# A change to a kernel

A Trainium2 kernel in raw Bass. Each change is traced through the code before it is run; then its result is given, and at the end why.

## The inputs

The reference program's inputs, by name, type and shape:

~~~text
L0_attn_X: float32 [32, 256, 128]
L0_attn_Wq: float32 [128, 1024]
L0_attn_bq: float32 [1024]
L0_attn_Wk: float32 [128, 1024]
L0_attn_Wv: float32 [128, 1024]
L0_attn_Wproj: float32 [1024, 128]
L0_attn_bproj: float32 [128]
L0_attn_Wr: float32 [128, 160]
L0_attn_br: float32 [160]
L0_attn_b_nd: float32 [10, 128]
L0_ffn_router_w: float32 [8, 128]
L0_ffn_w1: float32 [8, 512, 128]
L0_ffn_b1: float32 [8, 512]
L0_ffn_w2: float32 [8, 128, 512]
L0_ffn_b2: float32 [8, 128]
~~~

## The kernel

This version passes the check below. Parts that the changes do not touch are left out, as marked.

~~~python
from contextlib import ExitStack
import concourse.bass as bass
from concourse import mybir
ALU = mybir.AluOpType
ACT = mybir.ActivationFunctionType
AX_X = mybir.AxisListType.X
F32 = mybir.dt.float32
F32R = mybir.dt.float32r
U32 = mybir.dt.uint32
I32 = mybir.dt.int32
P = 128
BANK = 512
# ... lines 13 to 22 left out
def build(nc, X, Wq, bq, Wk, Wv, Wproj, bproj, Wr, br, b_nd, router_w, w1, b1, w2, b2, out):
    B, T, E = X.shape
# ... lines 25 to 27 left out
    NX, FF, _ = w1.shape
# ... lines 29 to 31 left out
    FC = FF // P
    BLOCKS = B * T // BANK
    PER = BANK // P
    TOP = 2
    ROWS = BANK // 2
    RT = ROWS // P
    STEPS = B * T // ROWS
    PLACES = (TOP * B * T - NX) // ROWS + NX
    SURE = TOP * B * T // ROWS
# ... lines 41 to 50 left out
    assert E == P and WIN == P and T == 2 * P and 2 * DQ == P and FC == 4 and NX == 8 and H == 16 and B == 32
    ctx = ExitStack()
    with ctx:
# ... lines 54 to 77 left out
        owner = sb("owner", [1, PLACES + 1], U32)
# ... lines 79 to 81 left out
        ROW2, RAW1 = FF + E, FF + FC
# ... lines 83 to 85 left out
        w2_raw = sb("w2_raw", [P, NX, FF])
# ... lines 87 to 122 left out
        w2b = sb("w2b", [P, WEIGHTS, ROW2])
        placed = sb("placed", [P, ROWS_AHEAD, RT, E])
        w1b = sb("w1b", [P, 2, 2 * FF], F32R)
        b1b = sb("b1b", [P, 2, FC])
# ... lines 127 to 132 left out
        hid = sb("hid", [P, 2, FC, ROWS])
# ... lines 134 to 137 left out
        w1raw = sb("w1raw", [P, WEIGHTS, RAW1])
# ... lines 139 to 143 left out
        w_raw = sb("w_raw", [P, 2, FF])
        lgT_at = top[0]
        w_turned = sb("w_turned", [P, 2, FF])
# ... lines 147 to 149 left out
        top[0] = weights_at + 4 * 2 * ROW2
        w2t = sb("w2t", [P, NX, FF])
# ... lines 152 to 158 left out
        b1T = sb("b1T", [P, NX * FC])
        rank = sb("rank", [P, NX])
        numi = sb("numi", [P, PLACES], I32)
        assert top[0] <= weights_at + 4 * 2 * ROW2
# ... lines 163 to 179 left out
        owner_f = sb("owner_f", [1, PLACES])
        num = sb("num", [P, PLACES])
# ... lines 182 to 184 left out
        past = sb("past", [1, PLACES, NX])
# ... lines 186 to 207 left out
        b1_r = sb("b1_r", [NX * FC, P])
# ... lines 209 to 221 left out
        x_place = nc.dram_tensor("x_place", [PLACES * ROWS + ROWS, E], F32)
        y_place = nc.dram_tensor("y_place", [PLACES * ROWS, E], F32)
        w1_d = nc.dram_tensor("w1_d", [NX, P, RAW1], F32)
        w2_d = nc.dram_tensor("w2_d", [NX, P, ROW2], F32)
# ... lines 226 to 263 left out
        w2_made = sem("w2_made")
        w2_put = sem("w2_put")
# ... lines 266 to 273 left out
        biases_put = sem("biases_put")
# ... lines 275 to 383 left out
                engine.wait_ge(w_made, k + 1)
            else:
                engine.wait_ge(counts_taken, 1)
        block = ctx.enter_context(nc.Block())
        @block.sync
        def _(sp):
            x_v = X.rearrange("b (u p) e -> p (b u) e", p=P)
            def load_x(q):
                sp.dma_start(acc[:, 16 * q:16 * q + 16, :], x_v[:, 16 * q:16 * q + 16, :]).then_inc(x_in[q], 16)
            sp.dma_start(rw_r[:, :], router_w).then_inc(small_in, 16)
            sp.dma_start(b_r[:, :], b_nd).then_inc(small_in, 16)
            sp.dma_start(b1_r[:, :], b1.rearrange("e (c f) -> (e c) f", c=FC)).then_inc(small_in, 16)
            load_x(0)
            sp.dma_start(br_row[:, :], br.partition_broadcast(1)).then_inc(wr_in, 16)
            sp.dma_start(wr_r[:, :], Wr).then_inc(wr_in, 16)
            load_x(1)
            sp.dma_start(bq_row[:, :], bq.partition_broadcast(1)).then_inc(wq_in, 16)
            sp.dma_start(wqk_r[:, 0, :], Wq).then_inc(wq_in, 16)
            load_x(2)
            load_x(3)
            sp.dma_start(wqk_r[:, 1, :], Wk).then_inc(wk_in, 16)
            sp.dma_start(wv_r[:, :], Wv).then_inc(wv_in, 16)
            sp.wait_ge(fill_made, 1)
            sp.dma_start(skew_rows(0, 0, H, P, P, ROW),
                         fill[:, :].unsqueeze(1).broadcast_to([P, H, P])).then_inc(filled, 16)
            def write_unit(i, g, t):
                sp.wait_ge(g_made[2 * g + t], i + 1)
                wait_from(sp, skew_in[2 * g + t], i * 16)
                src = gst[:, 2 * (g % 2) + t, :].rearrange("p (h j) -> p h j", h=PER)
                sp.dma_start(skew_rows(t, PER * g, PER, 0, P, ROW), src).then_inc(skew_out[t], 16)
                if t == 1:
                    sp.dma_start(skew_rows(t, PER * g, PER, P, P, ROW), src).then_inc(skew_out[t], 16)
            def read_unit(i, g, t):
                sp.wait_ge(skew_out[t], (i * GROUPS + g + 1) * 16 * (t + 1))
                wait_from(sp, logit_made, i * PAIRS + 2 * (g + 1) - PAIRS)
                dst, src = extra[:, PER * g:PER * g + PER, t * P:(t + 1) * P], skew_rows(t, PER * g, PER, P - 1, P, ROW - 1)
                sp.dma_start(dst, src).then_inc(skew_in[2 * g + t], 16)
            def positions(i, units):
                for n, (g, t) in enumerate(units):
                    write_unit(i, g, t)
                    if n > 0:
                        read_unit(i, *units[n - 1])
                read_unit(i, *units[-1])
            def spread_weights(seq):
                par = seq % 2
                sp.wait_ge(r_low, seq + 1)
                for u in range(2 * GROUPS):
                    wait_from(sp, g_made[u], seq - 1)
                for s, part in enumerate((r_hi, r_hi, r_lo)):
                    for a in range(2):
                        sp.dma_start(rT[par][s * PER * NB:(s + 1) * PER * NB, :, a, :].bitcast(F32),
                                     part[a * PER * NB:(a + 1) * PER * NB, :].bitcast(F32).rearrange("p (k q) -> p k q", q=T)
                                     ).then_inc(r_in[par], 16)
            out_v = out.rearrange("b (u p) e -> p (b u) e", p=P)
            def store(n):
                sp.wait_ge(added, 2 * TOP * (n + 1))
                sp.wait_ge(attn_added, QUADS * (2 * n + 2))
                sp.dma_start(out_v[:, PER * n:PER * n + PER, :], acc[:, PER * n:PER * n + PER, :]).then_inc(out_done, 16)
            zeros = zero[:, :].unsqueeze(1).broadcast_to([P, RT, E])
            zero_v = x_place[:, :].rearrange("(n p r) e -> n p r e", p=P, r=RT)
            def zero_block(n):
                sp.dma_start(zero_v[n, :, :, :], zeros).then_inc(zeroed, 16)
            def zero_pads(experts_of):
                sp.wait_ge(owner_made, 1)
                for e in experts_of:
                    row = sp.value_load(pad_row[0:1, e:e + 1], min_val=0, max_val=PLACES * ROWS)
                    sp.dma_start(x_place[bass.ds(row, ROWS), :].rearrange("(p r) e -> p r e", r=RT), zeros).then_inc(zeroed, 16)
            def fetch_rows(n):
                wait_from(sp, spread[n % XR], n // XR * 128)
                sp.dma_start(xrow[:, n % XR, :, :], x_v[:, PER * n:PER * n + PER, :]).then_inc(xrow_in[n % XR], 16)
            def load_turn(e):
                if e >= 2:
                    sp.wait_ge(misc_psum, TURN_UNIT[e - 2] + 1)
                sp.dma_start(w_raw[:, e % 2, :].rearrange("f (c h) -> f c h", c=FC),
                             w1[e, :, :].rearrange("(c f) h -> f c h", c=FC)).then_inc(w_in[e % 2], 16)
            def store_turn(e):
                sp.wait_ge(w_made, e + 1)
                sp.dma_start(w1_d[e, :, 0:FF], w_turned[:, e % 2, :]).then_inc(w_out[e % 2], 16)
            def others(q):
                if q - 1 in TURN_AT:
# ... lines 464 to 474 stand in the diff
                    if block_at[n] + 4 == q:
                        store(n)
            def sequence(i, more=True):
                others(4 * i)
                write_unit(i, *POSITIONS_OWN[0])
                write_unit(i, *POSITIONS_OWN[1])
                if more:
                    spread_weights(i + 1)
                read_unit(i, *POSITIONS_OWN[0])
                read_unit(i, *POSITIONS_OWN[1])
                others(4 * i + 1)
                if i == HALF - 1:
                    first_rows(1)
                positions(i, POSITIONS_OWN[2:])
                others(4 * i + 2)
                if i == HALF - 1:
                    first_rows(2)
                if more:
                    positions(i + 1, POSITIONS_AHEAD[:2])
                    others(4 * i + 3)
                    if i == HALF - 1:
                        first_rows(3)
                    positions(i + 1, POSITIONS_AHEAD[2:])
                else:
                    others(4 * i + 3)
            spread_weights(0)
# ... lines 501 to 519 stand in the diff
                g = b % WEIGHTS
                wait_from(sp, w1_low, b - WEIGHTS + 1)
                e = expert[b] = sp.value_load(owner[0:1, b:b + 1], min_val=0, max_val=NX - 1)
                sp.dma_start(w1raw[:, g, :], w1_d[bass.ds(e, 1), :, :].rearrange("a p c -> p (a c)")
                             ).then_inc(w1raw_in[g], 16)
            def second_weights(b):
                g = b % WEIGHTS
                wait_from(sp, y_made, b - WEIGHTS + 1)
                sp.dma_start(w2b[:, g, :], w2_d[bass.ds(expert[b], 1), :, :].rearrange("a p c -> p (a c)")
                             ).then_inc(w2b_in[g], 16)
            xp_v = x_place[:, :].rearrange("(u p) e -> p u e", p=P)
            yp_v = y_place[:, :].rearrange("(u p) e -> p u e", p=P)
            def block_rows(b, v):
                wait_from(sp, xb_psum, b - (ROWS_AHEAD - 1))
                sp.dma_start(placed[:, v, 0:RT, :], xp_v[:, RT * b:RT * b + RT, :]).then_inc(rows_in[v], 16)
            def block_out(b, u):
                sp.wait_ge(y_made, b + 1)
                sp.dma_start(yp_v[:, RT * b:RT * b + RT, :], yrow[:, u, :, :]).then_inc(y_out[u], 16)
            def experts(b, u, v):
                if b + WEIGHTS < PLACES:
                    first_weights(b + WEIGHTS)
                if b + 3 < PLACES:
                    block_rows(b + 3, (v + 3) % ROWS_AHEAD)
                if b + 1 < PLACES:
                    second_weights(b + 1)
                if b > 0:
                    block_out(b - 1, 1 - u)
            def first_rows(d):
                if d == 1:
# ... lines 549 to 555 stand in the diff
                    block_rows(0, 0)
                elif d == 2:
                    first_weights(1)
                    block_rows(1, 1)
                else:
                    second_weights(0)
                    first_weights(2)
                    block_rows(2, 2)
            for i in range(HALF):
                sequence(i)
            for b in range(PLACES):
                experts(b, b % 2, b % ROWS_AHEAD)
            block_out(PLACES - 1, (PLACES - 1) % 2)
            for i in range(HALF, B):
                sequence(i, i + 1 < B)
            for n in range(BLOCKS):
                if block_at[n] + 4 >= DS:
                    store(n)
            sp.wait_ge(out_done, 16 * BLOCKS)
        XN_DVE = (5, 6, 8, 9, 11, 12, 14, 15)
        def xn_ready(engine, k):
            dve_blocks = sum(1 for b in XN_DVE if b <= k)
            if k in XN_DVE:
                engine.wait_ge(xn_dve, dve_blocks)
            else:
                engine.wait_ge(xn_pool, k + 1 - dve_blocks)
        @block.gpsimd
        def _(pool):
            nc.gpsimd.memset(ident[:, :], 0.0).then_inc(const_made, 1)
            nc.gpsimd.memset(flip[:, :], 0.0).then_inc(const_made, 1)
            nc.gpsimd.memset(ones[:, :], 1.0).then_inc(const_made, 1)
            nc.gpsimd.memset(minus[:, :], -1.0).then_inc(const_made, 1)
            pool.wait_ge(const_made, 4)
            nc.gpsimd.affine_select(out=ident[:, :], in_=ident[:, :], compare_op=ALU.not_equal, fill=1.0, base=0,
                                    pattern=[[-1, P]], channel_multiplier=1).then_inc(const_made, 1)
            nc.gpsimd.affine_select(out=flip[:, :], in_=flip[:, :], compare_op=ALU.not_equal, fill=1.0, base=1 - P,
                                    pattern=[[1, P]], channel_multiplier=1).then_inc(const_made, 1)
            nc.gpsimd.memset(rwT[:, :], 0.0).then_inc(rwT_zero, 1)
            nc.gpsimd.memset(fill[:, :], -NEG).then_inc(fill_made, 1)
            for t in (pick_hi, pick_lo):
                nc.gpsimd.memset(t[:, :, :], 0.0).then_inc(pick_zero, 1)
            nc.gpsimd.memset(group[:, :, :, :], 0.0).then_inc(pick_zero, 1)
            pool.wait_ge(pick_zero, 3)
            nc.gpsimd.affine_select(out=pick_hi[:, :, :], in_=pick_hi[:, :, :], compare_op=ALU.not_equal, fill=1.0, base=0,
                                    pattern=[[0, RS // NB], [-1, NB]], channel_multiplier=1).then_inc(pick_zero, 1)
            nc.gpsimd.affine_select(out=pick_lo[:, :, :], in_=pick_lo[:, :, :], compare_op=ALU.not_equal, fill=1.0, base=0,
                                    pattern=[[0, RS // NB], [-1, NB]], channel_multiplier=1).then_inc(pick_zero, 1)
            nc.gpsimd.affine_select(out=group[:, :, :, :], in_=group[:, :, :, :], compare_op=ALU.not_equal, fill=1.0, base=0,
                                    pattern=[[0, 3], [-1, PER], [0, NB]], channel_multiplier=1).then_inc(pick_made, 1)
            pool.wait_ge(pick_zero, 5)
            nc.gpsimd.memset(pick_hi[:, PER:2 * PER, :], 0.0).then_inc(pick_made, 1)
            nc.gpsimd.memset(pick_lo[:, 0:PER, :], 0.0).then_inc(pick_made, 1)
            nc.gpsimd.memset(pick_lo[:, 2 * PER:, :], 0.0).then_inc(pick_made, 1)
            nc.gpsimd.memset(zero[:, :], 0.0).then_inc(zero_made, 1)
            nc.gpsimd.memset(one[:, :], 1.0).then_inc(mask_made, 1)
            nc.gpsimd.memset(upto[:, :], 1.0).then_inc(mask_made, 1)
            nc.gpsimd.memset(keep[:, :], 1.0).then_inc(mask_made, 1)
            pool.wait_ge(mask_made, 3)
            nc.gpsimd.affine_select(out=upto[:, :], in_=upto[:, :], compare_op=ALU.is_ge, fill=0.0, base=0,
                                    pattern=[[-1, P]], channel_multiplier=1).then_inc(mask_made, 1)
            nc.gpsimd.affine_select(out=keep[:, P:2 * P], in_=keep[:, P:2 * P], compare_op=ALU.is_gt, fill=0.0, base=0,
                                    pattern=[[-1, P]], channel_multiplier=1).then_inc(mask_made, 1)
            nc.gpsimd.affine_select(out=keep[:, 2 * P:], in_=keep[:, 2 * P:], compare_op=ALU.is_ge, fill=0.0, base=0,
                                    pattern=[[1, P]], channel_multiplier=-1).then_inc(mask_made, 1)
            for e in range(NX):
                nc.gpsimd.memset(rank[:, e:e + 1], float(NX - e)).then_inc(scan_const, 1)
            nc.gpsimd.iota(numi[:, :], [[1, PLACES]], base=0, channel_multiplier=0).then_inc(scan_const, 1)
            nc.gpsimd.affine_select(out=lower[:, :], in_=ones[:, :], compare_op=ALU.is_gt, fill=0.0, base=0,
                                    pattern=[[1, P]], channel_multiplier=-1).then_inc(scan_const, 1)
            def norm_block(k):
                wait_from(pool, xnT_psum, k - 2)
                for n in range(PER):
                    ins = nc.gpsimd.tensor_scalar(xn[:, k % 3, n, :], acc[:, PER * k + n, :],
                                                  mean[:, PER * k + n:PER * k + n + 1],
                                                  rstd[:, PER * k + n:PER * k + n + 1],
                                                  ALU.subtract, ALU.mult)
                ins.then_inc(xn_pool, 1)
            def split_q(i, par):
                nc.gpsimd.tensor_tensor(xq[:, :], xnT[:, i * T:i * T + T], one[:, :].broadcast_to([P, T]),
                                        ALU.add).then_inc(xq_plain, 1)
# ... lines 636 to 673 left out
            def spread_row(m):
                n, tile, k = m // (PER * TOP), m // TOP, m % TOP
                if m == 0:
                    pool.wait_ge(route, 2)
                    pool.wait_ge(zeroed, (PLACES - SURE + NX) * 16)
# ... lines 679 to 682 left out
            def fetch_row(m):
                n, t, k = m // (PER * TOP), m // TOP % PER, m % TOP
                if m == 0:
                    pool.wait_ge(y_out[0], (PLACES + 1) // 2 * 16)
                    pool.wait_ge(y_out[1], PLACES // 2 * 16)
# ... lines 688 to 719 left out
            def split_weights(b, u):
                g = b % WEIGHTS
                pool.wait_ge(w1raw_in[g], 16 * (b // WEIGHTS + 1))
                wait_from(pool, hid_made, (b - 1) * FC)
                nc.gpsimd.tensor_copy(b1b[:, u, :], w1raw[:, g, FF:RAW1])
                nc.gpsimd.tensor_copy(w1b[:, u, 0:FF], w1raw[:, g, 0:FF]).then_inc(w1_high, 1)
                pool.wait_ge(w1_high, b + 1)
                nc.gpsimd.tensor_tensor(w1b[:, u, FF:2 * FF], w1raw[:, g, 0:FF], w1b[:, u, 0:FF].bitcast(F32),
                                        ALU.subtract).then_inc(w1_low, 1)
            for i in range(B):
                if i == HALF:
                    for b in range(PLACES):
# ... lines 732 to 735 left out
        def _(act):
            for n, (dst, rows, cols) in enumerate(((rwT, P, NX), (bT, P, NB), (b1T, P, NX * FC))):
# ... lines 738 to 753 left out
            def turned_w2(e):
                act.wait_ge(w2_psum, e + 1)
                nc.scalar.copy(w2t[:, e, :], ps[:, W2_BANK[e % 2], :]).then_inc(w2_made, 1)
# ... lines 757 to 833 left out
            def experts(b, u):
                if b + 1 < PLACES:
# ... lines 836 to 838 left out
                for c in range(FC):
# ... lines 840 to 842 left out
                    act.wait_ge(hid_psum, b * FC + c + 1)
                    nc.scalar.activation(hid[:, u, c, :], ps[:, H_BANK[c], 0:ROWS], ACT.Gelu,
                                         bias=b1b[:, u, c:c + 1]).then_inc(hid_made, 1)
            def high_part(b, u):
                act.wait_ge(xb_psum, b + 1)
                wait_from(act, hid_psum, (b - 1) * FC)
# ... lines 849 to 872 left out
            for i in range(B):
                if i == HALF:
                    high_part(0, 0)
                    for b in range(PLACES):
# ... lines 877 to 880 left out
        def _(dve):
# ... lines 882 to 896 left out
                link(nc.vector.tensor_tensor(std[:, s], mean_e, mean_o, ALU.subtract))
                link(nc.vector.scalar_tensor_tensor(out=std[:, s], in0=std[:, s], scalar=0.25, in1=std[:, s],
                                                    op0=ALU.mult, op1=ALU.mult))
                link(nc.vector.tensor_tensor(var[:, s], dev_e, dev_o, ALU.add))
                link(nc.vector.scalar_tensor_tensor(out=var[:, s], in0=var[:, s], scalar=1.0 / E, in1=std[:, s],
                                                    op0=ALU.mult, op1=ALU.add))
                nc.vector.tensor_scalar(var[:, s], var[:, s], EPS, None, ALU.add).then_inc(var_ready, 1)
            def inverse_deviations(n, lo, hi):
                dve.wait_ge(std_ready, n + 1)
                nc.vector.reciprocal(rstd[:, lo:hi], std[:, lo:hi]).then_inc(rstd_ready, 1)
            def centre(dst, bank, cols, made):
                nc.vector.scalar_tensor_tensor(out=dst, in0=ps[:, bank, 0:cols], scalar=-1.0 / E, in1=dst,
                                               op0=ALU.mult, op1=ALU.add).then_inc(made, 1)
            take_stats(0)
            dve.wait_ge(stats_made, 1)
            variances(0, 16)
            dve.wait_ge(mean_psum, 1)
            centre(wr_r[:, :], WR_MEAN_BANK, H * NB, wr_centred)
            dve.wait_ge(wr_centred, 1)
            nc.vector.tensor_copy(wr_hi[:, :], wr_r[:, :]).then_inc(wr_split, 1)
            dve.wait_ge(small_made, 4)
            nc.vector.tensor_copy(brev_hi[:, :], brev[:, :]).then_inc(brev_split, 1)
            dve.wait_ge(wr_split, 1)
            nc.vector.tensor_tensor(wr_lo[:, :], wr_r[:, :], wr_hi[:, :].bitcast(F32), ALU.subtract).then_inc(wr_split, 1)
            dve.wait_ge(brev_split, 1)
            nc.vector.tensor_tensor(brev_lo[:, :], brev[:, :], brev_hi[:, :].bitcast(F32), ALU.subtract
                                    ).then_inc(brev_split, 1)
            inverse_deviations(0, 0, 16)
            dve.wait_ge(basis_psum, 1)
            nc.vector.tensor_copy(group_of[:, :], ps[0:RS, BASIS_BANK, P:P + PER]).then_inc(basis_made, 1)
            dve.wait_ge(basis_made, 1)
            nc.vector.tensor_tensor(basis[:, :].rearrange("p (n j) -> p n j", n=PER),
                                    ps[0:RS, BASIS_BANK, 0:P].unsqueeze(1).broadcast_to([RS, PER, P]),
                                    group_of[:, :].unsqueeze(2).broadcast_to([RS, PER, P]), ALU.mult).then_inc(basis_made, 1)
            take_stats(1)
            take_stats(2)
            take_stats(3)
            dve.wait_ge(stats_made, 4)
            variances(16, TILES)
            def norm_block(k):
                dve.wait_ge(xnT_psum, k - 2)
                for n in range(PER):
                    ins = nc.vector.tensor_scalar(xn[:, k % 3, n, :], acc[:, PER * k + n, :],
                                                  mean[:, PER * k + n:PER * k + n + 1],
                                                  rstd[:, PER * k + n:PER * k + n + 1], ALU.subtract, ALU.mult)
                ins.then_inc(xn_dve, 1)
            def low_weights(w, scale):
                dve.wait_ge(qk_high, w + 1)
                nc.vector.scalar_tensor_tensor(out=wqk_lo[:, w, :], in0=wqk_r[:, w, :], scalar=scale,
                                               in1=wqk_hi[:, w, :].bitcast(F32), op0=ALU.mult,
                                               op1=ALU.subtract).then_inc(qk_low, 1)
            def keep_logits(j):
                dve.wait_ge(lg_psum, j + 1)
                src = ps[:, LG_BANK, :].rearrange("p (t c x) -> p t c x", t=PER, c=PER)
                nc.vector.tensor_copy(lg[:, 16 * j:16 * j + 16, :].rearrange("p (c t) e -> p t c e", c=PER),
                                      src[:, :, :, 0:NX]).then_inc(lg_made, 1)
            dve.wait_ge(mean_psum, 3)
            for k in range(2):
                centre(wqk_r[:, 0, k * BANK:(k + 1) * BANK], Q_MEAN_BANK[k], BANK, qk_centred)
            inverse_deviations(1, 16, TILES)
            dve.wait_ge(mean_psum, 5)
            for k in range(2):
                centre(wqk_r[:, 1, k * BANK:(k + 1) * BANK], K_MEAN_BANK[k], BANK, qk_centred)
            dve.wait_ge(rstd_ready, 2)
            norm_block(5)
            dve.wait_ge(mean_psum, 7)
            for k in range(2):
                centre(wv_r[:, k * BANK:(k + 1) * BANK], V_MEAN_BANK[k], BANK, wv_centred)
            dve.wait_ge(qk_centred, 4)
            low_weights(0, 1.0)
            norm_block(6)
            low_weights(1, -SCALE)
            norm_block(8)
            norm_block(9)
            keep_logits(0)
            norm_block(11)
            norm_block(12)
            keep_logits(1)
            norm_block(14)
            norm_block(15)
# ... lines 977 to 983 stand in the diff
            ranks = rank[:, :].unsqueeze(1).broadcast_to(wide)
            upto_all = scan[1]
            def over(v):
                return v[:, :].unsqueeze(2).broadcast_to(wide)
            def sums(dst, src, d, size):
                nc.vector.tensor_copy(dst[:, 0:d], src[:, 0:d])
                link(nc.vector.tensor_tensor(dst[:, d:], src[:, d:], src[:, 0:size - d], ALU.add))
            def routing(q):
                if q == 0:
                    link(nc.vector.tensor_reduce(m1[:, :], lg[:, :, :], AX_X, ALU.max))
                    link(nc.vector.tensor_tensor(one2[:, :, :], lg[:, :, :], over(m1), ALU.is_equal))
                elif q == 1:
                    link(nc.vector.tensor_tensor(one2[:, :, :], one2[:, :, :], ranks, ALU.mult))
                    link(nc.vector.tensor_reduce(r1[:, :], one2[:, :, :], AX_X, ALU.max))
                elif q == 2:
                    link(nc.vector.tensor_tensor(one1[:, :, :], one2[:, :, :], over(r1), ALU.is_equal))
                    link(nc.vector.scalar_tensor_tensor(out=lg2[:, :, :], in0=one1[:, :, :], scalar=-BIG,
                                                        in1=lg[:, :, :], op0=ALU.mult, op1=ALU.add))
                elif q == 3:
                    link(nc.vector.tensor_reduce(m2[:, :], lg2[:, :, :], AX_X, ALU.max))
                    link(nc.vector.tensor_tensor(one2[:, :, :], lg2[:, :, :], over(m2), ALU.is_equal))
                elif q == 4:
                    link(nc.vector.tensor_tensor(one2[:, :, :], one2[:, :, :], ranks, ALU.mult))
                    link(nc.vector.tensor_reduce(r1[:, :], one2[:, :, :], AX_X, ALU.max))
                elif q == 5:
                    link(nc.vector.tensor_tensor(one2[:, :, :], one2[:, :, :], over(r1), ALU.is_equal))
                    nc.vector.tensor_tensor(m2[:, :], m2[:, :], m1[:, :], ALU.subtract).then_inc(route, 1)
                    link(nc.vector.tensor_tensor(chosen[:, :, :], one1[:, :, :], one2[:, :, :], ALU.add))
                elif q == 6:
                    sums(scan[0], chosen, 1, TILES)
                    sums(scan[1], scan[0], 2, TILES)
                elif q == 7:
                    sums(scan[0], scan[1], 4, TILES)
                    sums(scan[1], scan[0], 8, TILES)
                elif q == 8:
                    sums(scan[0], scan[1], 16, TILES)
                    sums(scan[1], scan[0], 32, TILES)
                    nc.vector.tensor_copy(tally[:, :], upto_all[:, TILES - 1, :]).then_inc(tally_made, 1)
                elif q == 4 * COUNT_AT + 1:
                    link(nc.vector.tensor_copy(num[:, :], numi[:, :]))
                    link(nc.vector.tensor_scalar(steps[:, :], num[:, 0:STEPS], float(ROWS), None, ALU.mult))
                    per_step = [P, NX, STEPS]
                    dve.wait_ge(counts_taken, 1)
                    link(nc.vector.tensor_tensor(over_by[:, :, :], counts[:, 1, :].unsqueeze(2).broadcast_to(per_step),
                                                 steps[:, :].unsqueeze(1).broadcast_to(per_step), ALU.is_gt))
                    link(nc.vector.tensor_reduce(nblk[:, :], over_by[:, :, :], AX_X, ALU.add))
                elif q == 10:
                    sums(ends[0], nblk, 1, NX)
                    sums(ends[1], ends[0], 2, NX)
                    sums(ends[0], ends[1], 4, NX)
                elif q == 11:
                    per_block = [1, PLACES, NX]
                    link(nc.vector.tensor_tensor(past[:, :, :], num[0:1, :].unsqueeze(2).broadcast_to(per_block),
                                                 ends[0][0:1, :].unsqueeze(1).broadcast_to(per_block), ALU.is_ge))
                    link(nc.vector.tensor_reduce(owner_f[:, :], past[:, :, :], AX_X, ALU.add))
                    link(nc.vector.tensor_scalar(owner[:, 0:PLACES], owner_f[:, :], float(NX - 1), None, ALU.min))
                elif q == 12:
                    link(nc.vector.tensor_tensor(first[:, :], ends[0][:, :], nblk[:, :], ALU.subtract))
                    link(nc.vector.scalar_tensor_tensor(out=pad_f[:, :], in0=first[0:1, :], scalar=float(ROWS),
                                                        in1=counts[0:1, 1, :], op0=ALU.mult, op1=ALU.add))
                    nc.vector.tensor_copy(pad_row[:, :], pad_f[:, :]).then_inc(owner_made, 1)
                    link(nc.vector.scalar_tensor_tensor(out=first[:, :], in0=first[:, :], scalar=float(ROWS),
                                                        in1=counts[:, 0, :], op0=ALU.mult, op1=ALU.add))
                    link(nc.vector.tensor_tensor(upto_all[:, :, :], upto_all[:, :, :], chosen[:, :, :], ALU.subtract))
                elif q == 13:
                    link(nc.vector.tensor_tensor(upto_all[:, :, :], upto_all[:, :, :],
                                                 first[:, :].unsqueeze(1).broadcast_to(wide), ALU.add))
                    link(nc.vector.tensor_tensor(lg2[:, :, :], one1[:, :, :], upto_all[:, :, :], ALU.mult))
                elif q == 14:
                    link(nc.vector.tensor_reduce(r1[:, :], lg2[:, :, :], AX_X, ALU.add))
                    link(nc.vector.tensor_copy(place[:, :, 0], r1[:, :]))
                    link(nc.vector.tensor_tensor(lg2[:, :, :], one2[:, :, :], upto_all[:, :, :], ALU.mult))
                elif q == 15:
                    link(nc.vector.tensor_reduce(r1[:, :], lg2[:, :, :], AX_X, ALU.add))
                    dve.wait_ge(route_exp, 1)
                    link(nc.vector.tensor_scalar(den[:, :], ex[:, :], 1.0, None, ALU.add))
                    link(nc.vector.reciprocal(wtop[:, :, 0], den[:, :]))
                    link(nc.vector.tensor_tensor(wtop[:, :, 1], ex[:, :], wtop[:, :, 0], ALU.mult))
                    nc.vector.tensor_copy(place[:, :, 1], r1[:, :]).then_inc(route, 1)
            def take_counts(n):
# ... lines 1064 to 1167 left out
            def low_x(b, u):
# ... lines 1169 to 1171 left out
                wait_from(dve, hid_psum, (b - 1) * FC)
                nc.vector.tensor_tensor(xb_lo[u][:, :], ps[:, XB_BANK[u], 0:ROWS], xb_hi[u][:, :].bitcast(F32),
                                        ALU.subtract).then_inc(xb_low, 1)
            def block_y(b, u, k):
                dve.wait_ge(y_psum, b + 1)
                wait_from(dve, y_out[u], k * 16)
                nc.vector.tensor_tensor(yrow[:, u, :, :], ps[:, Y_BANK[u], 0:ROWS].rearrange("p (t e) -> p t e", t=RT),
                                        w2b[:, b % WEIGHTS, FF:ROW2].unsqueeze(1).broadcast_to([P, RT, E]),
                                        ALU.add).then_inc(y_made, 1)
            def experts(b, u, k):
                if b + 1 < PLACES:
# ... lines 1183 to 1185 left out
            for i in range(B):
                if i == HALF:
                    low_x(0, 0)
                    for b in range(PLACES):
                        experts(b, b % 2, b // 2)
                    block_y(PLACES - 1, (PLACES - 1) % 2, (PLACES - 1) // 2)
# ... lines 1192 to 1199 left out
        def _(pe):
            pe.wait_ge(const_made, 6)
            pe.wait_ge(small_in, 48)
            for n, (src, rows, cols) in enumerate(((rw_r, NX, E), (b_r, NB, WIN), (b1_r, NX * FC, P))):
# ... lines 1204 to 1234 left out
            def turn_w2(e):
                wait_from(pe, w2_made, e - 1)
                for c in range(FC):
# ... lines 1238 to 1252 left out
            def expert_in(b, u, k):
                pe.wait_ge(w1_low, b + 1)
                pe.wait_ge(xb_low, b + 1)
                for c in range(FC):
                    wait_from(pe, hid_made, (b - 1) * FC + c + 1)
                    f = slice(c * P, (c + 1) * P)
                    product(ps[:, H_BANK[c], 0:ROWS], ((w1b[:, u, f], w1b[:, u, FF + c * P:FF + (c + 1) * P]),
                                                  (xb_hi[u][:, :], xb_lo[u][:, :]))).then_inc(hid_psum, 1)
            def expert_out(b, u, k):
                pe.wait_ge(hid_made, (b + 1) * FC)
# ... lines 1263 to 1265 left out
                for t in range(RT):
                    for c in range(FC):
                        mm = nc.tensor.matmul(ps[:, Y_BANK[u], t * P:(t + 1) * P], hid[:, u, c, t * P:(t + 1) * P],
                                              w2b[:, g, c * P:(c + 1) * P], start=(c == 0), stop=(c == FC - 1))
                mm.then_inc(y_psum, 1)
            def experts(b, u, k, v, turn):
                if b + 1 < PLACES:
# ... lines 1273 to 1276 left out
            def unit(count):
# ... lines 1278 to 1289 left out
                elif kind == "w":
                    pe.wait_ge(w_in[n % 2], (n // 2 + 1) * 16)
                    for c in range(FC):
# ... lines 1293 to 1435 left out
            pe.wait_ge(w2_made, NX)
            pe.wait_ge(lg_made, 4)
            for i in range(B):
                if i == HALF:
# ... lines 1440 to 1444 left out
                    for b in range(PLACES):
                        experts(b, b % 2, b // 2, b % ROWS_AHEAD, b // ROWS_AHEAD)
                    expert_out(PLACES - 1, (PLACES - 1) % 2, (PLACES - 1) // 2)
                    pe.wait_ge(y_made, PLACES)
# ... lines 1449 to 1471 left out
~~~

## The check

Each version is built for the chip and then run in the instruction-level simulator with its race detector on. The run must end, and the outputs must be finite and agree with the reference within bounds. A version can fail by a data race, a semaphore race, a deadlock, NaN or inf, wrong values, a read of memory that it has not written, or a refusal by the build. The simulator fills memory that was never written with NaN and refuses most reads of bytes that still belong to an earlier tile. The race detector takes semaphore waits and drains, with what follows from them, as order. Queue order serves between TensorE's matmuls and transposes, except in the row-tile case below; on another engine it does not order a compute instruction's write after an earlier compute instruction's read, whatever the distance. It also counts as data races, when nothing orders them, two engines on one PSUM bank and 32-partition quadrant, reads included; two matmuls from different row tiles of one tiling mode into one bank and quadrant; and two Pool instructions in which different Q7 cores both read or both write the same 16 partitions, the cores being counted from each operand's start partition. A wait on an engine's compute instruction covers its earlier compute instructions. Most reads of SBUF or PSUM bytes last written under another tensor's name are refused, padding included.

## Change 1, to the kernel above

~~~diff
--- before.py
+++ after.py
@@ -464,11 +464,18 @@
                     store_turn(TURN_AT[q - 1])
                     if TURN_AT[q - 1] + 2 < NX:
                         load_turn(TURN_AT[q - 1] + 2)
-                for n in range(SURE, PLACES):
-                    if (n - SURE) // 2 == q:
-                        zero_block(n)
-                if 13 <= q < 17:
-                    zero_pads(range(2 * (q - 13), 2 * (q - 12)))
+                if q == 1:
+                    load_turn(1)
+                if q == 6:
+                    sp.dma_start(w1_d[:, :, FF:RAW1].rearrange("e p c -> p e c"),
+                                 b1T[:, :].rearrange("p (e c) -> p e c", c=FC)).then_inc(biases_put, 16)
+                if q == 7:
+                    sp.dma_start(w2_d[:, :, FF:ROW2].rearrange("e p c -> p e c"),
+                                 b2.partition_broadcast(P)).then_inc(biases_put, 16)
+                if 3 <= q < 3 + PLACES - SURE:
+                    zero_block(SURE + q - 3)
+                if 13 <= q < 16:
+                    zero_pads(range(3 * (q - 13), min(3 * (q - 12), NX)))
                 for n in range(BLOCKS):
                     if rows_at[2 * n] - 2 == q:
                         fetch_rows(n)
@@ -501,19 +508,16 @@
             sp.dma_start(w2_raw[:, :, :], w2.rearrange("e h f -> h e f")).then_inc(w2_in, 16)
             sp.dma_start(wproj[:, :, :], Wproj.rearrange("(k d) e -> d k e", d=P)).then_inc(proj_in, 16)
             sp.dma_start(bproj_bc[:, :], bproj.partition_broadcast(P)).then_inc(bproj_in, 16)
+            load_turn(0)
             sp.wait_ge(filled, 16)
             write_unit(0, *POSITIONS_AHEAD[0])
+            for e in range(0, NX, 2):
+                sp.wait_ge(w2_made, e + 2)
+                sp.dma_start(w2_d[e:e + 2, :, 0:FF].rearrange("e p c -> p e c"), w2t[:, e:e + 2, :]).then_inc(w2_put, 16)
             sp.wait_ge(w2_psum, NX)
             read_unit(0, *POSITIONS_AHEAD[0])
             positions(0, POSITIONS_AHEAD[1:])
-            sp.wait_ge(w2_made, NX)
-            sp.dma_start(w2_d[:, :, 0:FF].rearrange("e p c -> p e c"), w2t[:, :, :]).then_inc(w2_put, 16)
-            load_turn(0)
-            load_turn(1)
             sp.wait_ge(small_made, 3)
-            sp.dma_start(w1_d[:, :, FF:RAW1].rearrange("e p c -> p e c"),
-                         b1T[:, :].rearrange("p (e c) -> p e c", c=FC)).then_inc(biases_put, 16)
-            sp.dma_start(w2_d[:, :, FF:ROW2].rearrange("e p c -> p e c"), b2.partition_broadcast(P)).then_inc(biases_put, 16)
             sp.wait_ge(zero_made, 1)
             expert = {}
             def first_weights(b):
@@ -549,7 +553,7 @@
                     for u in range(2):
                         sp.wait_ge(w_out[u], NX // 2 * 16)
                     sp.wait_ge(biases_put, 32)
-                    sp.wait_ge(w2_put, 16)
+                    sp.wait_ge(w2_put, 16 * NX // 2)
                     for n in range(XR):
                         sp.wait_ge(spread[n], TILES * TOP // XR * 16)
                     first_weights(0)
@@ -977,7 +981,7 @@
             keep_logits(2)
             keep_logits(3)
             dve.wait_ge(lg_made, 4)
-            dve.wait_ge(w2_put, 16)
+            dve.wait_ge(w2_put, 16 * NX // 2)
             dve.wait_ge(scan_const, 2 + NX)
             dve.wait_ge(mask_made, 6)
             wide = [P, TILES, NX]
~~~

### Trace

1. The hunks in order.
 - `others(q)`: `load_turn(1)` at q=1; the b1 bias copy (`b1T` to `w1_d`) at q=6 and the b2 copy (to `w2_d`) at q=7, both on `biases_put`; `zero_block` one per q from q=3; `zero_pads` three experts per q from q=13.
 - SP prologue: `load_turn(0)` moves ahead of `wait_ge(filled, 16)`. The single `w2t` store becomes four two-expert stores on `w2_put`, ahead of `wait_ge(w2_psum, NX)`. The old store, both loads and the bias copies go.
 - `first_rows(1)`: the `w2_put` threshold becomes `16 * NX // 2`.
 - DVE before routing: the same threshold.

2. Zero blocks. T=256, B=32, ROWS=256, so PLACES = (16384-8)//256 + 8 = 63+8 = 71 and SURE = 64. The old code zeroed n=64..70 at q=0..3. The new condition `3 <= q < 10` gives n = 64+q-3: q=3 gives 64, q=6 gives 67, q=9 gives 70. Seven blocks, none lost, and `wait_ge(zero_made, 1)` still stands before the sequence loop.

3. Pads. q=13 gives `range(0, 3)`, q=14 `range(3, 6)`, q=15 `range(6, min(9, 8))`, that is 6 and 7. Eight pads. Pool's `zeroed` threshold is (71-64+8)*16 = 240, and 15 DMAs give 15*16 = 240. The pads end one q earlier than before, and each batch still waits for `owner_made`, which routing q=12 sets. Could a pad now overlap a zero block in a new way? The blocks still precede the pads on the same SP queue, with no more and no fewer waits between them. DMA order on one queue is not completion order, by the Trainium skill's DMA page; both sources are `zeros`, so the values agree whichever lands last, but equal values do not order the two writes. The relation of these two groups is not altered by the diff.

4. `w2_put`. Stores run at e=0,2,4,6, each after `w2_made >= e+2`: 2, 4, 6, 8. ACT's `turned_w2(e)` attaches the increment to the copy that fills `w2t[:, e, :]`, so slices e and e+1 are complete. Shapes: `w2_d[e:e+2, :, 0:FF]` rearranged is [128,2,512], and `w2t[:, e:e+2, :]` is [128,2,512]. Legal.

5. Can four DMAs sharing one semaphore satisfy a wait early? The Trainium skill's DMA page warns that partial increments of several DMAs can fill a count. The total is 4*16 = 64 and both printed waits ask for 16*8//2 = 64, which is the full sum of all issued increments. No partial mix reaches it. DVE's routing writes and the `w2_d` reads remain behind every store.

6. Does waiting for `w2_made` 8 before `read_unit` and `positions(0, POSITIONS_AHEAD[1:])` close a cycle? SP formerly waited there for `w2_psum` 8. PE's `turn_w2(7)` has `wait_from(pe, w2_made, e - 1)`, so 6 turned copies were already needed at this point. The new demand is for the last two ACT copies, which wait only on `w2_psum`. A cycle needs ACT to place a wait on SP's later position writes between copies 5 and 7. `gst` has slots `2 * (g % 2) + t`, four in all, so the first four units wait for no slot. ACT's issue order is in left-out lines; no printed line shows such a wait. PE's `wait_ge(w2_made, NX)` before its main loop fits with the copies ending in the prologue.

7. Bias copies. `b1T` is written by ACT before `small_made` 3, and `sp.wait_ge(small_made, 3)` stays before the loop. The copy now reads `b1T` at q=6. Who could overwrite it before then? It sits with `rank` and `numi` in the span bounded by `weights_at + 4 * 2 * ROW2`, the first two slots of `w2b`. `numi` is read as late as routing q = 4*COUNT_AT+1, which precedes 10, so that span stays live into the loop. The first `w2b` write is `second_weights(0)` in `first_rows(3)`, at i=HALF-1, after `first_rows(1)` has waited `biases_put` 32. Two DMAs give 32. Closed.

8. `load_turn(1)` at q=1. PE's turn of expert 1 waits `w_in[1] >= 16`. SP at q=1 may first run `store_turn` and `load_turn(2)` if `TURN_AT` has key 0; these wait for expert 0's transpose, whose load is already issued in the prologue. Expert 1's own store comes at its key plus one. With one expert per key and expert 0 first, that is q=2 or later, after the load. The table's values are left out; nothing printed gives a cycle.

9. `load_turn(0)` early. It writes `w_raw[:, 0, :]`, 2048 bytes per partition, now with no SP wait ahead of it. Before, `g_made` and `w2_made` stood in front. Does `w_raw` share bytes with a prologue buffer still in use? `lgT_at = top[0]` is taken after `w_raw`, so what starts there falls on `w_turned`, beyond `w_raw`. `w2t` starts at `weights_at` + 5120 and ends at 21504. With three weight slots and four row slots, `w2b` is 7680, `placed` 4096, `w1b` 8192 and `b1b` 32 bytes, 20000 in all, then left-out buffers, then `hid` with 8192, then `w1raw`; `w_raw` is declared after that, though a left-out reset could move it. The staging buffers' addresses are left out, so an overlap with them is neither shown nor excluded. The semaphore side holds: `w_in[0]` gets 16, and its next increment in `load_turn(2)` waits for `misc_psum`.

10. Weighing. All counts match: 240 for `zeroed`, 64 for `w2_put`, 32 for `biases_put`. The riskiest new access is the ungated write to `w_raw[:, 0, :]`; the printed placement of `lgT_at` after it speaks for free bytes, with a race against an unseen staging buffer as the remaining possibility. The hidden ACT order is a smaller one. The forecast is that the version passes.

Verdict before the run: it passes the check (chance of passing: 69 in 100).

### Result

The version passed the check.

## Why change 1 passed

A near version deadlocked:

~~~text
DeadlockException: Deadlock detected!
simulate(): machine quiescent with 13 timeline(s) still parked — deadlock:
  Core 0: DVE waits for SP, SP waits for DVE.
  Core 0: DVE is stuck at I-12171 (EventSemaphore, just before kernel.py:1100): w2_put (Sem139) is 0 and must be >= 16. SP I-233 (DMACopy, kernel.py:468) would add 16, but comes 11 instructions after I-218, where SP is stuck; 7 more instructions would add to it.
  Core 0: SP is stuck at I-218 (DMACopy, kernel.py:413): g_made5 (Sem198) is 0 and must be >= 1. DVE I-12182 (TensorCopy, kernel.py:1108) would add 1, but comes 13 instructions after I-12171, where DVE is stuck; 31 more instructions would add to it.
[cut]
~~~

From that version to this one (the hunks that bear on the fault; one other is left out):

~~~diff
--- before.py
+++ after.py
@@ -465,18 +465,16 @@
                     if TURN_AT[q - 1] + 2 < NX:
                         load_turn(TURN_AT[q - 1] + 2)
-                if 1 <= q <= NX:
-                    sp.dma_start(w2_d[q - 1, :, 0:FF], w2t[:, q - 1, :]).then_inc(w2_put, 16)
                 if q == 1:
                     load_turn(1)
-                if q == 9:
+                if q == 6:
                     sp.dma_start(w1_d[:, :, FF:RAW1].rearrange("e p c -> p e c"),
                                  b1T[:, :].rearrange("p (e c) -> p e c", c=FC)).then_inc(biases_put, 16)
-                if q == 10:
+                if q == 7:
                     sp.dma_start(w2_d[:, :, FF:ROW2].rearrange("e p c -> p e c"),
                                  b2.partition_broadcast(P)).then_inc(biases_put, 16)
-                if 4 <= q < 4 + PLACES - SURE:
-                    zero_block(SURE + q - 4)
-                if 13 <= q < 17:
-                    zero_pads(range(2 * (q - 13), 2 * (q - 12)))
+                if 3 <= q < 3 + PLACES - SURE:
+                    zero_block(SURE + q - 3)
+                if 13 <= q < 16:
+                    zero_pads(range(3 * (q - 13), min(3 * (q - 12), NX)))
                 for n in range(BLOCKS):
                     if rows_at[2 * n] - 2 == q:
@@ -514,8 +512,10 @@
             sp.wait_ge(filled, 16)
             write_unit(0, *POSITIONS_AHEAD[0])
+            for e in range(0, NX, 2):
+                sp.wait_ge(w2_made, e + 2)
+                sp.dma_start(w2_d[e:e + 2, :, 0:FF].rearrange("e p c -> p e c"), w2t[:, e:e + 2, :]).then_inc(w2_put, 16)
             sp.wait_ge(w2_psum, NX)
             read_unit(0, *POSITIONS_AHEAD[0])
             positions(0, POSITIONS_AHEAD[1:])
-            sp.wait_ge(w2_made, NX)
             sp.wait_ge(small_made, 3)
             sp.wait_ge(zero_made, 1)
@@ -982,5 +982,5 @@
             keep_logits(3)
             dve.wait_ge(lg_made, 4)
-            dve.wait_ge(w2_put, 16)
+            dve.wait_ge(w2_put, 16 * NX // 2)
             dve.wait_ge(scan_const, 2 + NX)
             dve.wait_ge(mask_made, 6)
~~~

The place most open to breaking is the DVE wait ahead of routing: DVE stops at `dve.wait_ge(w2_put, 16 * NX // 2)` until every store of `w2t` has landed. Those stores must therefore come from SP before SP waits for anything that DVE makes after that line. In the passing version the loop `for e in range(0, NX, 2)` stands in SP's prologue, right after `write_unit(0, *POSITIONS_AHEAD[0])` and before `positions(0, POSITIONS_AHEAD[1:])`. Each store waits only for `w2_made`, which ACT raises. Four stores of 16 give 64, the full sum that the wait asks for.

The near version issued the stores inside `others(q)`, at `1 <= q <= NX`, after the position writes. The message shows the cycle: DVE is stuck with `w2_put` at 0, needing 16. SP is stuck at I-218, a position write, with `g_made5` at 0. DVE I-12182 would raise it but comes 13 instructions after I-12171, where DVE is stuck. SP's first store, I-233, comes 11 instructions after I-218.

The rule comes from the code and the message: each queue runs in order, so two waits never end when the producer for each stands behind the other. The threshold did not cause it, since even 16 was unreachable. The full count of 64 serves another end: the Trainium skill's DMA page says a partial count over several DMAs proves no one transfer.

On a chip. No chip run of this version is shown, and a pass in the simulator leaves that open.

The trace in hindsight. The forecast was right. Steps 4 and 5 carry the counts: waits on 2, 4, 6, 8 and a sum of 64. Step 6 asked whether the stores' new place closes a cycle, but looked only at PE, ACT and SP; it never set DVE's wait on `w2_put` against SP's later waits on `g_made`, the cycle that the near version hit.

Step 3 is false in "with no more and no fewer waits between them", and so in its last sentence: the last zero block moves from q=3 to q=9, so the SP waits between those two places no longer stand between it and the first pads at q=13.

Step 9 is false in "now with no SP wait ahead of it", which step 10 repeats as "ungated": `sp.wait_ge(fill_made, 1)` and the `sp.wait_ge(r_low, seq + 1)` of `spread_weights(0)` still stand ahead of `load_turn(0)`.

Step 8's "that is q=2 or later, after the load" leans on keys that no printed line fixes, since `others(q)` runs the `TURN_AT[q - 1]` part before `load_turn(1)`. The pass bears it out: a store of expert 1 ahead of its load would have waited for `w_made` without end.

Steps 6, 8 and 9 rested partly on left-out lines: ACT's order, the values of `TURN_AT`, and the staging addresses. The pass settles all three doubts for the simulator.

To carry over. When a DMA that another engine waits for is moved along a queue, list the waits that now stand before it and check that none needs something the waiting engine makes after its own wait.
